# A change to a kernel

A Trainium2 kernel in Tile. Each change is traced through the code before it is run; then its result is given, and at the end why.

## The inputs

The reference program's inputs, by name, type and shape:

~~~text
L0_attn_x: float32 [4, 512, 1024]
L0_ffn_W_base: float32 [1024, 1024]
L0_ffn_b_base: float32 [1024]
L0_ffn_W_gate: float32 [8, 1024]
L0_ffn_A: float32 [8, 16, 1024]
L0_ffn_B: float32 [8, 1024, 16]
L1_attn_wq_a: float32 [256, 1024]
L1_attn_q_a_ln_w: float32 [256]
L1_attn_wq_b: float32 [4096, 256]
L1_attn_wkv_a: float32 [128, 1024]
L1_attn_kv_a_ln_w: float32 [64]
L1_attn_wkv_b: float32 [6144, 64]
L1_attn_wo: float32 [1024, 4096]
L1_ffn_W: float32 [1024, 1024]
L1_ffn_b: float32 [1024]
L1_ffn_A: float32 [8, 16, 1024]
L1_ffn_B: float32 [8, 1024, 16]
L1_ffn_router_W: float32 [8, 1024]
L1_ffn_router_b: float32 [8]
~~~

## The kernel

This version passes the check below. Parts that the changes do not touch are left out, as marked.

~~~python
import math
from contextlib import ExitStack
import concourse.bass as bass
import concourse.tile as tile
from concourse import mybir
from concourse.masks import make_causal_mask, make_identity
from concourse._compat import with_exitstack
F32 = mybir.dt.float32
FR = mybir.dt.float32r
AF = mybir.ActivationFunctionType
ALU = mybir.AluOpType
AX = mybir.AxisListType
PSUM = bass.MemoryType.PSUM
DRAM = bass.MemoryType.DRAM
P = 128
NB, S, D = 4, 512, 1024
NT = NB * S // P
TPB = S // P
ND = D // P
E, R = 8, 16
ER = E * R
H, NOPE, ROPE, VD, KVR, QR = 32, 64, 64, 128, 64, 256
HG = 8
NG = H // HG
HQ = 4
# ... lines 26 to 33 left out
W1B = (ER + D) // 4
KINDS = ("b11", "t1", "t2", "b22", "t3", "b21", "t4")
@with_exitstack
def block_kernel(ctx: ExitStack, tc: tile.TileContext, a: dict, out: bass.AP):
    nc = tc.nc
    V, A, G, T = nc.vector, nc.scalar, nc.gpsimd, nc.tensor
    const = ctx.enter_context(tc.tile_pool(name="const", bufs=1))
    small = ctx.enter_context(tc.tile_pool(name="small", bufs=3))
    dram = ctx.enter_context(tc.tile_pool(name="scratch", bufs=1, space=DRAM))
# ... lines 43 to 53 left out
    epsilons = {}
    for eps in (1e-5, 1e-6):
        epsilons[eps] = const.tile([P, 1], F32, name=f"eps{len(epsilons)}")
# ... lines 57 to 68 left out
    def f32(t):
        return t.bitcast(F32)
    def rsqrt(v, n, eps, name="y2", bufs=3):
        root = small.tile([P, n], F32, name="root")
        A.activation(root, v, AF.Sqrt, bias=epsilons[eps])
        y = small.tile([P, n], F32, name="y")
        V.reciprocal(y, root)
        t = small.tile([P, n], F32, name="nt")
        V.scalar_tensor_tensor(out=t, in0=y, scalar=-0.5, in1=y, op0=ALU.mult, op1=ALU.mult)
        V.scalar_tensor_tensor(out=t, in0=v, scalar=eps, in1=t, op0=ALU.add, op1=ALU.mult)
        y2 = small.tile([P, n], F32, name=name, bufs=bufs)
        V.scalar_tensor_tensor(out=y2, in0=t, scalar=1.5, in1=y, op0=ALU.add, op1=ALU.mult)
        return y2
    def statistics(xs, tag="", bufs=3, junk=()):
        n = len(xs)
        mv = small.tile([P, n, 2], F32, name=f"mv{tag}", bufs=bufs)
        for k, xt in enumerate(xs):
            if k < len(junk):
                nm = small.tile([P, 1], F32, name="nm")
                A.activation(junk[k], xt, AF.Identity, scale=-1.0 / D, accum_out=nm)
                sq = small.tile([P, 1], F32, name="sq")
                A.activation(junk[k], xt, AF.Square, bias=nm, accum_out=sq)
                V.tensor_scalar(mv[:, k, 0:1], nm, -1.0, None, ALU.mult)
                V.tensor_scalar(mv[:, k, 1:2], sq, 1.0 / D, None, ALU.mult)
                continue
            st = small.tile([P, 2, 6], F32, name="st")
            for c in range(2):
                V.bn_stats(st[:, c, :], xt[:, c * 512 : (c + 1) * 512])
            V.bn_aggr(mv[:, k, :], st)
        return mv, rsqrt(mv[:, :, 1], n, 1e-5, f"rstd{tag}", bufs)
    def normalise(dst, xt, mv, rstd, k):
        return V.tensor_scalar(dst, xt, mv[:, k, 0:1], rstd[:, k : k + 1], ALU.subtract, ALU.mult)
# ... lines 101 to 103 left out
    def matmul3(ps, ah, al, bh, bl, start, stop, **kw):
        T.matmul(ps, lhsT=al, rhs=bh, start=start, stop=False, **kw)
        T.matmul(ps, lhsT=ah, rhs=bl, start=False, stop=False, **kw)
        T.matmul(ps, lhsT=ah, rhs=bh, start=False, stop=stop, **kw)
    def transposed(h, pools, ptp, sums=None):
# ... lines 109 to 111 left out
        for half in range(2):
# ... lines 113 to 116 left out
            part = slice(half * 4, half * 4 + 4)
# ... lines 118 to 126 left out
    def load_split(pool, stage, src, shape, name, eng=None):
# ... lines 128 to 134 left out
    GA, GB = 20, 12
    NQA, NQ = GA // 4, NGR // 4
    wpools, aside = ExitStack(), ExitStack()
    with tc.tile_pool(name="a_hTB", bufs=1) as hTBp, tc.tile_pool(name="a_WB", bufs=GB // 4) as WBp, \
            tc.tile_pool(name="a_work", bufs=2) as wk:
# ... lines 140 to 176 left out
        def mix(q, w, j, psp):
            ps = psp.tile([P, 4, P], F32, name="ps")
# ... lines 179 to 181 left out
            xs = xv[:, j, 4 * q : 4 * q + 4]
            V.tensor_tensor(xs, xs, ps.rearrange("p g (n l) -> p g n l", n=NB), ALU.add)
        psA, psB = ExitStack(), ExitStack()
        with tc.tile_pool(name="a_hB", bufs=1) as hBp, tc.tile_pool(name="a_hA", bufs=2) as hAp:
# ... lines 186 to 189 left out
            with tc.tile_pool(name="a_pt", bufs=NQ - NQA, space=PSUM, side="right") as ptp:
                for j in range(TPB):
                    hA = hAp.tile([P, GA, P], F32, name="hA")
                    xs = [x[:, n * TPB + j, :] for n in range(NB)]
                    mv, rstd = statistics(xs, junk=[junk] * (1 + j % 2))
# ... lines 195 to 199 left out
                    for q in range(NQ):
                        pt = ptp.tile([P, 4, P], F32, name="pt")
                        for g in range(4 * q, 4 * q + 4):
                            src = hA[:, g, :] if g < GA else hB[j][:, g - GA, :]
# ... lines 204 to 206 left out
                    for g in range(GA):
                        T.matmul(gA[g // 4][:, g % 4, :], lhsT=hA[:, g, :], rhs=hA[:, g, :],
                                 start=(j == 0 and g % 4 == 0), stop=(j == TPB - 1),
                                 skip_group_check=True)
# ... lines 211 to 228 left out
        with tc.tile_pool(name="a_ps", bufs=4, space=PSUM) as psp:
# ... lines 230 to 248 left out
    def base(hts, w, cols, pop, part):
        hh, hl = hts
        po = []
        for c0, c1 in cols[part]:
            ps = pop.tile([P, 512], F32, name="po")
            for ch in range(ND):
                wh, wl = w[ch]
# ... lines 256 to 259 left out
    def weigh(po, rw, ptp, wk):
        hw = wk.tile([P, E, R], F32, name="hw")
# ... lines 262 to 266 left out
        hwl = wk.tile([P, P], FR, name="hwl")
        split_psum(hwh, hwl, pt[:, 0, :])
        return hwh, hwl
    def finish(xt, po, hw, cols, bt, to=None):
        at = 0
        first = cols[-1][1] - D
        for s, (c0, c1) in enumerate(cols):
            skip = first if s == 0 else 0
            n = c1 - c0 - skip
            matmul3(po[s][:, skip : c1 - c0], hw[0], hw[1], bt[0][:, at : at + n],
                    bt[1][:, at : at + n], start=False, stop=True, skip_group_check=True)
            done = V.tensor_tensor(xt[:, at : at + n], xt[:, at : at + n],
                                   po[s][:, skip : c1 - c0], ALU.add)
            if to is not None:
                nc.sync.dma_start(out=to[:, at : at + n], in_=xt[:, at : at + n])
            at += n
        return done
    LAST = slice(2, 3)
    order = [n * TPB + j for j in range(TPB) for n in range(NB)]
    x_d = [[dram.tile([P, 512], F32, name=f"x_d{t}_{k}") for k in range(2)] for t in range(NT)]
    rawp = ctx.enter_context(tc.tile_pool(name="raw", bufs=1))
    NA = QR + KVR + ROPE
    wA = []
    def split_shared(pool, ch):
        r = rawA[:, ch * NA : (ch + 1) * NA]
        h, l = (pool.tile([P, NA], FR, name=f"wA{ch}{k}") for k in "hl")
# ... lines 293 to 299 stand in the diff
        for k in range(2):
            nc.sync.dma_start(out=room[:, 2 * k * W1B : 2 * (k + 1) * W1B],
                              in_=a["w1"][c + k * ND // 2][:, 2 * s * W1B : 2 * (s + 1) * W1B])
# ... lines 303 to 312 stand in the diff
            nc.sync.dma_start(
                out=w1_d[kind, s][:, :, c, :],
# ... lines 315 to 320 stand in the diff
    stats1, hts1, c1 = {}, {}, ExitStack()
    order1 = order[:1] + [1, 2] + [t for t in order[1:] if t not in (1, 2, 3)]
    order1.insert(6, 3)
    def turn1(s, ptp):
        h = hp1.tile([P, D], F32, name="h")
        n, j = divmod(order1[s], TPB)
        normalise(h, x[:, order1[s], :], *stats1[j], n)
        return transposed(h, (hTh1, hTl1), ptp)
    with tc.tile_pool(name="b_h", bufs=2) as hp, tc.tile_pool(name="b_hTh", bufs=2) as hTh, \
            tc.tile_pool(name="b_hTl", bufs=2) as hTl, tc.tile_pool(name="b_w", bufs=1) as bwp, \
            tc.tile_pool(name="b_work", bufs=2) as wk, \
            tc.tile_pool(name="b_pt", bufs=2, space=PSUM) as ptp, \
            tc.tile_pool(name="b_po", bufs=6, space=PSUM) as pop:
        with tc.tile_pool(name="b_stB", bufs=1) as stage:
            b0h, b0l = load_split(bwp, stage, a["b0T"], [P, D], "b0", G)
        bias0 = broadcast_rows(bwp, a["b0"], D, "bias0")
        def route(lg):
            def best(values):
                m = small.tile([P, 1], F32, name="best")
                V.tensor_reduce(m, values, AX.X, ALU.max)
                eq = wk.tile([P, E], F32, name="eq")
                V.scalar_tensor_tensor(out=eq, in0=values, scalar=m, in1=rank,
                                       op0=ALU.is_equal, op1=ALU.mult)
                k = small.tile([P, 1], F32, name="key")
                V.tensor_reduce(k, eq, AX.X, ALU.max)
                one = wk.tile([P, E], F32, name="one")
# ... lines 347 to 350 left out
            V.scalar_tensor_tensor(out=rest, in0=one1, scalar=NEG, in1=lg, op0=ALU.mult, op1=ALU.add)
            m2, one2 = best(rest)
            e2 = small.tile([P, 1], F32, name="e2")
            V.tensor_tensor(e2, m2, m1, ALU.subtract)
            A.activation(e2, e2, AF.Exp)
            w1 = small.tile([P, 1], F32, name="w1")
            V.tensor_scalar(w1, e2, 1.0, None, ALU.add)
            V.reciprocal(w1, w1)
            w2 = small.tile([P, 1], F32, name="w2")
            V.tensor_tensor(w2, e2, w1, ALU.mult)
            rw = wk.tile([P, E], F32, name="rw")
            V.tensor_scalar(rw, one1, w1, None, ALU.mult)
            V.scalar_tensor_tensor(out=rw, in0=one2, scalar=w2, in1=rw, op0=ALU.mult, op1=ALU.add)
            return rw
        def routed(po):
            lg = wk.tile([P, E], F32, name="lg")
            V.tensor_copy(lg, po[0][:, ER : ER + E])
            return route(lg)
        def turn0(s):
            t = order[s]
            h = hp.tile([P, D], F32, name="h")
            with tc.high_priority() if s < 2 else ExitStack():
                normed.append(normalise(h, x[:, t, :], *stats0[s // NB], s % NB))
            return transposed(h, (hTh, hTl), ptp)
        normed = []
# ... lines 376 to 388 stand in the diff
                po[s + 1] = base(hts[s + 1], w0, W0_COLS, pop, slice(0, 1))
            q, k = divmod(s, NB)
            hw = weigh(po[s], routed(po[s]), ptp, wk) if s + 1 < NT else hw_last
            if s + 1 < NT:
                po[s + 1] += base(hts[s + 1], w0, W0_COLS, pop, slice(1, 2))
            if k == 1 and q + 1 < TPB:
                with tc.issue_after(normed[1].ins):
                    stats0[q + 1] = statistics([x[:, n * TPB + q + 1, :] for n in range(NB)])
            if s + 2 < NT:
                hts[s + 2] = turn0(s + 2)
            if s == NT - 1:
                hts1[1] = turn1(1, ptp)
            G.tensor_tensor(x[:, t, :], x[:, t, :], bias0, ALU.add)
            if s == NT - 2:
                hw_last = weigh(po[s + 1], routed(po[s + 1]), ptp, wk)
            if s + 1 < NT:
                po[s + 1] += base(hts[s + 1], w0, W0_COLS, pop, LAST)
            if s == NT - 2:
# ... lines 407 to 410 left out
                hts1[0] = turn1(0, ptp)
            done = finish(x[:, t, :], po.pop(s), hw, W0_COLS, (b0h, b0l))
# ... lines 413 to 428 left out
    slots = [ctx.enter_context(tc.tile_pool(name="slots", bufs=1))] * 2
    attn = ExitStack()
    cc = attn.enter_context(tc.tile_pool(name="c_const", bufs=1))
    wqp = attn.enter_context(tc.tile_pool(name="c_wq", bufs=2))
    inp = attn.enter_context(tc.tile_pool(name="c_in", bufs=2))
    qp = attn.enter_context(tc.tile_pool(name="c_q", bufs=2))
# ... lines 435 to 439 left out
    def fetch_query(qd):
        hs = slice(qd * HQ, (qd + 1) * HQ)
# ... lines 442 to 457 left out
    def prepare_query(fetched, psp, name="po"):
        pe, wqn, wk_ = fetched
        wh = wqp.tile([P, 2, HQ, P], FR, name="wqh")
        wl = wqp.tile([P, 2, HQ, P], FR, name="wql")
        A.copy(wh[:, :, :, NOPE:P], pe)
        G.tensor_tensor(wl[:, :, :, NOPE:P], pe, f32(wh[:, :, :, NOPE:P]), ALU.subtract)
        ps = psp.tile([P, 2, HQ, KVR], F32, name=name)
# ... lines 465 to 471 left out
        return slots[k].tile([P, ND * W1B], F32, name="slot" + "ABC"[k])
# ... lines 473 to 486 left out
    queries, probs, pTs, contexts, wouts = {}, {}, {}, {}, {}
    lo_, hi_, mid = slice(NOPE, NOPE + 32), slice(NOPE + 32, P), slice(NOPE, P)
    def query(u, psp, name):
        g, b, i = units[u]
        wh, wl = wqs[2 * g + i // HQ]
        q = batches[g, b][0]
        ps = psp.tile([P, S], F32, name=name)
# ... lines 494 to 497 left out
    def rotate_query(u):
        ps = queries[u]
        f = qp.tile([P, S], F32, name="qf")
        A.copy(f, ps)
        t2 = qp.tile([P, S], F32, name="t2", bufs=1)
# ... lines 503 to 515 left out
    with tc.tile_pool(name="c1_w", bufs=1, side="right") as wap, \
            tc.tile_pool(name="c1_work", bufs=2) as wk, \
            tc.tile_pool(name="c1_pt", bufs=2, space=PSUM) as ptp, \
# ... lines 519 to 530 left out
        def project(s, hts):
            hh, hl = hts
            pq = pqp.tile([P, NA], F32, name="pq")
            for ch in range(ND):
                matmul3(pq, hh[:, ch, :], hl[:, ch, :], wA[ch][0], wA[ch][1],
                        start=(ch == 0), stop=(ch == ND - 1))
            j = order1[s] % TPB
            ss = small.tile([P, 2], F32, name="ss")
            junk = wk.tile([P, QR], F32, name="junk")
            A.activation(junk, pq[:, 0:QR], AF.Square, scale=QR ** -0.5, accum_out=ss[:, 0:1])
            A.activation(junk[:, 0:KVR], pq[:, QR : QR + KVR], AF.Square, scale=KVR ** -0.5,
                         accum_out=ss[:, 1:2])
            rs = rsqrt(ss, 2, 1e-6)
            qn = wk.tile([P, QR], F32, name="qn")
            kf = wk.tile([P, P], F32, name="kf")
            A.mul(qn, pq[:, 0:QR], rs[:, 0:1])
            V.scalar_tensor_tensor(out=kf[:, 0:KVR], in0=pq[:, QR : QR + KVR],
                                   scalar=rs[:, 1:2], in1=kvlnw, op0=ALU.mult, op1=ALU.mult)
            pe = QR + KVR
            half = ROPE // 2
            t1 = wk.tile([P, ROPE], F32, name="kt1")
            V.tensor_tensor(t1, pq[:, pe : pe + ROPE], ropeN[:, 0, j, :], ALU.mult)
            t2 = wk.tile([P, ROPE], F32, name="kt2")
            V.tensor_tensor(t2[:, 0:half], pq[:, pe + half : pe + ROPE],
                            ropeN[:, 1, j, 0:half], ALU.mult)
            V.tensor_tensor(t2[:, half:ROPE], pq[:, pe : pe + half],
                            ropeN[:, 1, j, half:ROPE], ALU.mult)
            V.tensor_tensor(kf[:, KVR:P], t1, t2, ALU.add)
            return qn, kf
        def keep(s, qk):
            qn, kf = qk
            b, j = divmod(order1[s], TPB)
            at = slice(j * P, (j + 1) * P)
# ... lines 564 to 604 left out
    slots.append(ctx.enter_context(tc.tile_pool(name="slotC", bufs=1, side="right")))
    with ExitStack() as c2:
        wup = c2.enter_context(tc.tile_pool(name="c2_wout", bufs=1, side="right"))
        cxp = c2.enter_context(tc.tile_pool(name="c2_cx", bufs=2, side="right"))
        xsp = c2.enter_context(tc.tile_pool(name="c2_x", bufs=5, side="right"))
        pso = c2.enter_context(tc.tile_pool(name="c2_pso", bufs=1, space=PSUM, side="right"))
# ... lines 611 to 619 left out
        OF = {3: 0, 2: 512, 1: 896, 0: 1152}
# ... lines 621 to 625 left out
        def divisors(u, rs2):
# ... lines 627 to 631 left out
            for k in range(P // 32):
                at = slice(k * 32, (k + 1) * 32)
# ... lines 634 to 640 left out
        def scores(u):
            g, b, i_ = units[u]
            f, h, l = queries.pop(u)
            _, kT, kF, _ = batches[g, b]
# ... lines 645 to 650 left out
            for i in range(TPB - 1, -1, -1):
# ... lines 652 to 655 left out
                else:
                    at = slice((i - 1) * P, i * P)
                    matmul3(ps[:, 0:n], h[:, at], l[:, at], kT[:, 0, 0:n], kT[:, 1, 0:n],
                            start=True, stop=True)
                to = p[:, OF[i] : OF[i] + n]
# ... lines 661 to 684 left out
        def context(u):
            g, b, i = units[u]
            k = batches[g, b][3]
            if i == 0:
                contexts[g, b] = cxp.tile([P, HG // 2, S], F32, name="cx")
# ... lines 690 to 699 left out
        def project(g, b, behind):
            cx, w = contexts.pop((g, b)), wouts[g]
            def add(name, a0, a1, op):
                t = cxp.tile([P, HG // 4, P], F32, name=name, bufs=1)
                V.tensor_tensor(t, a0, a1, op)
                return t
            def split(src):
                h = cxp.tile([P, HG // 4, P], FR, name="cxh", bufs=3)
                l = cxp.tile([P, HG // 4, P], FR, name="cxl", bufs=3)
                A.copy(h, src)
                G.tensor_tensor(l, src, f32(h), ALU.subtract)
                return h, l
            for j in range(0, TPB, 2):
                a11, a12, a21, a22 = (cx[:, k : k + HG // 4, t * P : (t + 1) * P]
                                      for t in (j, j + 1) for k in (0, HG // 4))
                at, xs = {}, {}
                for t, k in ((0, 0), (1, 1), (0, 1), (1, 0)):
                    at[t, k] = x_d[b * TPB + j + t][k]
                    xs[t, k] = xsp.tile([P, 512], F32, name="xs")
                    nc.sync.dma_start(out=xs[t, k], in_=at[t, k])
                s1 = add("s1", a21, a22, ALU.add)
                parts = [split(a11), split(s1)]
                s2 = add("s2", s1, a11, ALU.subtract)
                s4 = add("s4", a12, s2, ALU.subtract)
                s3 = add("s1", a11, a21, ALU.subtract)
                later = [s2, s4, s3, a12, a22]
                banks = {}
                for kind, bank, start, to, last in (
                        ("b11", 0, True, (0, 0), False), ("t1", 1, True, (1, 1), False),
                        ("t2", 0, False, (0, 1), False), ("b22", 1, False, (0, 1), True),
                        ("t3", 0, False, (1, 1), True), ("b21", 1, True, (0, 0), True),
                        ("t4", 0, False, (1, 0), True)):
                    bank = "ab"[(bank + j // 2) % 2]
                    advance(behind)
                    if start:
                        banks[bank] = pso.tile([P, 512], F32, name=f"po{bank}")
                    h, l = parts.pop(0)
                    if later:
                        parts.append(split(later.pop(0)))
                    for c, (wh, wl) in enumerate(w[kind]):
                        matmul3(banks[bank], h[:, c, :], l[:, c, :], wh, wl,
                                start=start and c == 0, stop=c == HG // 4 - 1,
# ... lines 742 to 749 stand in the diff
                        nc.sync.dma_start(out=at[to], in_=xs[to])
                    yield
        def fetch_output(g, pr):
            room = slot(2)
            wo = [room[:, k * D : (k + 1) * D] for k in range(2)]
            for k in range(2):
                nc.sync.dma_start(out=wo[k], in_=a["woT"][g * HG + 2 * pr + k])
            wv = room[:, 2 * D : 2 * D + 2 * KVR].rearrange("p (k d) -> p k d", k=2)
            nc.sync.dma_start(out=wv, in_=a["wv"][:, g * HG + 2 * pr : g * HG + 2 * pr + 2, :])
            return wo, wv
        def prepare_output(g, fetched):
            wouts[g] = {}
            room = raw()[:, 0 : 6 * 512].rearrange("p (k n) -> p k n", k=6)
            prs = [c + k for c in range(HG // 4) for k in (0, HG // 4)]
            def block(n, half, to):
                nonlocal fetched
                wo, wv = fetched
                po = pso.tile([P, 512], F32, name="po" + "ab"[half])
                for k in range(2):
                    T.matmul(po[k * KVR : (k + 1) * KVR, :], lhsT=wv[:, k, :],
                             rhs=wo[k][:, half * 512 : half * 512 + 512], start=True, stop=True)
                A.copy(room[:, to, :], po)
                if half and n + 1 < len(prs):
                    fetched = fetch_output(g, prs[n + 1])
            def keep(kind, at, less=None):
                src = room[:, at, :]
                if less is not None:
                    a0, a1 = less
# ... lines 778 to 783 left out
            def steps():
# ... lines 785 to 806 left out
                yield
                keep("b11", 5)
                yield
                keep("t1", 5, (0, 5))
                yield
                keep("b22", 3)
                yield
                keep("t2", 4, (3, 5))
                yield
                keep("t3", 0, (3, 0))
                yield
                keep("b21", 1)
                yield
                keep("t4", 1, (1, 4))
                yield
            return steps()
        def advance(gen, n=1):
            for _ in range(n):
                if gen is not None:
                    next(gen, None)
        w1, xo, w1p = {}, {}, []
        def load_w1(kind, s, k=None):
            shape = [P, 2, ND // 2, W1B]
            if k is None:
                w = w1p[s].tile(shape, FR, name=f"w{kind}{s}")
# ... lines 832 to 845 stand in the diff
                    nc.sync.dma_start(out=tiles[t][:, k * 512 : (k + 1) * 512], in_=x_d[2 * q + t][k])
        filler = None
        cx = behind = None
        for u in range(NU + 3):
            B, i = divmod(u - 3, HG)
            g, b = divmod(B, NB)
            if i == 0 and B > 0:
                filler = project(*divmod(B - 1, NB), behind)
            per = ((4, 1, 0) if i % 2 else (1, 1, 0)) if b else (1, 2, 0) if i >= HG // 2 else (3, 3, 1)
            if B == 0:
                per = (0, 0, 2)
            if b == 0 and i == (HG // 2 if g else 0) and g < NG:
                behind = filler = prepare_output(g, wo_raw)
            sc = scores(u) if u < NU else iter(())
            tn = turn(u - 1) if 0 < u <= NU else iter(())
            if u >= 3 and u % 2:
                cx = context(u - 3)
            advance(sc)
            advance(sc)
            advance(cx)
            advance(filler, per[0])
            if u + 1 < NU:
                split_query(u + 1)
            advance(sc)
            advance(sc)
            advance(tn)
            advance(tn)
            advance(filler, per[1])
            if u < NU:
                g, b, i = units[u]
                if (b, i) == (NB - 1, 3) and g + 1 < NG:
                    wqs[2 * g + 2] = prepare_query(wq_raw, pso, "pob")
                if (b, i) == (0, 0) and g > 0:
                    wqs[2 * g + 1] = prepare_query(wq_raw, pso, "pob")
# ... lines 880 to 882 left out
                rotate_query(u + 2)
            advance(filler, per[2])
            advance(tn)
            if u < NU:
                g, b, i = units[u]
                if i == 2 and u + HG < NU:
                    nx = units[u + HG]
                    batches[nx[:2]] = load_batch(*nx[:2])
                if b == 0 and i == 0:
                    wo_raw = fetch_output(g, 0)
                if (b, i) in ((NB - 1, 0), (NB - 1, 4)) and g + 1 < NG:
# ... lines 894 to 917 stand in the diff
        def fetch_x(q):
# ... lines 919 to 933 stand in the diff
                pt = ptp.tile([P, 4, P], F32, name="pt")
                for c in range(4):
                    ch = half * 4 + c
                    T.transpose(pt[:, c, :], hs[q][t][:, ch * P : (ch + 1) * P], ident)
                blocks[t, half] = abp.tile([P, ND // 2, P], F32, name=f"a{t}{half}")
                A.copy(blocks[t, half], pt)
                r0, r1 = max(Q_START - j * P, 0), min(Q_END - j * P, P)
                if r0 < r1:
                    if half == 0:
# ... lines 943 to 962 stand in the diff
                yield split(s2)
                s4 = add("s4", a12, s2, ALU.subtract)
                yield split(s4)
# ... lines 966 to 1013 stand in the diff
        V.tensor_tensor(s, sums[1], sums[2], ALU.add)
        V.tensor_tensor(s, s, sums[3], ALU.add)
        V.tensor_scalar(s, s, 1.0 / (Q_END - Q_START), None, ALU.mult)
        part = wk.tile([P, E, ND], F32, name="part")
        V.tensor_tensor(part, rwT, s.rearrange("p c o -> p o c").to_broadcast([P, E, ND]), ALU.mult)
        each = small.tile([P, E], F32, name="each")
# ... lines 1020 to 1025 stand in the diff
        V.tensor_reduce(nmx, lg, AX.X, ALU.max, negate=True)
# ... lines 1027 to 1039 stand in the diff
            ps = lop.tile([P, 512], F32, name="lo")
            matmul3(ps, *hw[q, t], bt1[0][:, at], bt1[1][:, at], start=True, stop=True)
            V.tensor_tensor(xo[q][t][:, at], xo[q][t][:, at], ps, ALU.add)
            if (q % 2, t) != (1, 1):
# ... lines 1044 to 1125 stand in the diff
    def corr_dim(r):
        return dim * math.log(orig_max / (r * 2 * math.pi)) / (2 * math.log(base))
    low = max(math.floor(corr_dim(beta_fast)), 0)
    high = min(math.ceil(corr_dim(beta_slow)), dim - 1)
    hi = high + 0.001 if low == high else float(high)
    ramp = np.clip((np.arange(dim // 2, dtype=np.float32) - low) / (hi - low), 0.0, 1.0)
    keep = 1.0 - ramp
    extra = 1.0 / base ** (np.arange(0, dim, 2, dtype=np.float32) / dim)
    inter = extra / factor
    inv_freq = inter * (1.0 - keep) + extra * keep
    freqs = np.outer(np.arange(seq_len, dtype=np.float32), inv_freq)
    emb = np.concatenate([freqs, freqs], axis=-1)
    return np.cos(emb).astype(np.float32), np.sin(emb).astype(np.float32)
def _laid_out(i):
    import numpy as np
    even_odd = np.concatenate([np.arange(0, ROPE, 2), np.arange(1, ROPE, 2)])
    half = ROPE // 2
    cos, sin = _cos_sin(S)
    by_tile = lambda t: t.reshape(TPB, P, ROPE).transpose(1, 0, 2)
    signed = np.concatenate([-sin[:, :half], sin[:, half:]], axis=1)
    signed_T = np.concatenate([sin[:, :half], -sin[:, half:]], axis=1)
# ... lines 1147 to 1149 left out
    chunks = lambda w: w.T.reshape(ND, P, -1)
# ... lines 1151 to 1189 left out
~~~

## The check

Each version is built for the chip and then run in the instruction-level simulator with its race detector on. The run must end, and the outputs must be finite and agree with the reference within bounds. A version can fail by a data race, a semaphore race, a deadlock, NaN or inf, wrong values, a read of memory that it has not written, or a refusal by the build. The simulator fills memory that was never written with NaN and refuses most reads of bytes that still belong to an earlier tile. Tile gives a tile its slot at its first write; tiles of one tag take their slots in the order in which the code first writes them, while other ready work may be reordered; a deadlock over slots is found when the kernel is built.

## Change 1, to the kernel above

~~~diff
--- before.py
+++ after.py
@@ -293,7 +293,9 @@
         A.copy(h, r)
         G.tensor_tensor(l, r, f32(h), ALU.subtract)
         wA.append((h, l))
-    w1_d = {(kind, s): dram.tile([P, 1 + (kind[0] == "t"), ND // 2, W1B], F32,
+    whole = [(kind, s) for kind in KINDS for s in range(2)
+             if kind[0] == "b" and (s or kind == "b11")]
+    w1_d = {(kind, s): dram.tile([P, 2 - ((kind, s) in whole), ND // 2, W1B], F32,
                                  name=f"w1_{kind}{s}") for kind in KINDS for s in range(2)}
     def fetch_w1(room, u):
         c, s = divmod(u, 2)
@@ -303,10 +305,15 @@
     def prepare_w1(room, u):
         c, s = divmod(u, 2)
         b11, b12, b21, b22 = (room[:, k * W1B : (k + 1) * W1B] for k in range(4))
-        for n, (kind, to, a0, a1) in enumerate((("t1", b11, b12, b11), ("t3", b12, b22, b12),
-                                                ("t2", b22, b22, b11), ("t4", b21, b21, b22))):
-            V.tensor_tensor(to, a0, a1, ALU.subtract)
-            n = 4 + 2 * ((4 * u + n) % 3)
+        for kind, to, a0, a1 in (("t1", b11, b12, b11), ("b22", b22, None, None),
+                                 ("t3", b12, b22, b12), ("t2", b22, b22, b11),
+                                 ("b21", b21, None, None), ("t4", b21, b21, b22)):
+            if (kind, s) in whole:
+                continue
+            if a0 is not None:
+                V.tensor_tensor(to, a0, a1, ALU.subtract)
+            n = 4 + 2 * (len(kept) % 3)
+            kept.append((kind, s, c))
             h, l = (room[:, (n + k) * W1B : (n + k + 1) * W1B].bitcast(FR) for k in range(2))
             A.copy(h, to)
             G.tensor_tensor(l, to, f32(h), ALU.subtract)
@@ -315,6 +322,7 @@
                 in_=room[:, n * W1B : (n + 2) * W1B].rearrange("p (k n) -> p k n", k=2))
         if u + 1 < ND:
             fetch_w1(room, u + 1)
+    kept = []
     firstp = ctx.enter_context(tc.tile_pool(name="c_wA0", bufs=1))
     def raw():
         return rawp.tile([P, ND * NA], F32, name="raw")
@@ -376,13 +384,12 @@
         hts = {0: turn0(0), 1: turn0(1)}
         po = {0: base(hts[0], w0, W0_COLS, pop, slice(0, 3))}
         room1 = raw()
-        for kind in ("b11", "b22", "b21"):
+        for kind, s in whole:
             row, col = int(kind[1]) - 1, int(kind[2]) - 1
-            for s in range(2):
-                nc.sync.dma_start(
-                    out=w1_d[kind, s][:, 0],
-                    in_=a["w1"][row * ND // 2 : (row + 1) * ND // 2, :,
-                                (2 * s + col) * W1B : (2 * s + col + 1) * W1B].rearrange("c p n -> p c n"))
+            nc.sync.dma_start(
+                out=w1_d[kind, s][:, 0],
+                in_=a["w1"][row * ND // 2 : (row + 1) * ND // 2, :,
+                            (2 * s + col) * W1B : (2 * s + col + 1) * W1B].rearrange("c p n -> p c n"))
         fetch_w1(room1, 0)
         for s, t in enumerate(order):
             if s + 1 < NT:
@@ -742,8 +749,7 @@
                                 skip_group_check=True)
                         if c + 1 < HG // 4:
                             yield
-                    with tc.high_priority() if (g, b) == (NG - 1, NB - 1) else ExitStack():
-                        V.tensor_tensor(xs[to], xs[to], banks[bank], ALU.add)
+                    V.tensor_tensor(xs[to], xs[to], banks[bank], ALU.add)
                     if last and (g, b) == (NG - 1, 0):
                         V.bn_stats(stats_d[j + to[0]][:, to[1], :], xs[to])
                     if last:
@@ -832,14 +838,15 @@
             else:
                 w = slots[k].tile(shape, FR, name="slot" + "ABC"[k])
             w1[kind, s] = w
-            if kind[0] == "t":
+            if (kind, s) in whole:
+                nc.sync.dma_start(out=f32(w)[:, 1], in_=w1_d[kind, s][:, 0])
+            else:
                 nc.sync.dma_start(out=f32(w), in_=w1_d[kind, s])
-            else:
-                nc.sync.dma_start(out=f32(w)[:, 1], in_=w1_d[kind, s][:, 0])
-        def split_w1(kind, s, eng):
+        def split_w1(kind, s, cs, eng):
             w = w1[kind, s]
-            A.copy(w[:, 0], f32(w)[:, 1])
-            eng.tensor_tensor(w[:, 1], f32(w)[:, 1], f32(w)[:, 0], ALU.subtract)
+            for c in cs:
+                A.copy(w[:, 0, c], f32(w)[:, 1, c])
+                eng.tensor_tensor(w[:, 1, c], f32(w)[:, 1, c], f32(w)[:, 0, c], ALU.subtract)
         def load_x(q, tiles):
             for t in range(2):
                 for k in range(2):
@@ -894,24 +901,23 @@
                     wq_raw = fetch_query(2 * g + 2 + i // 4)
                 if (g, b) == (NG - 1, NB - 1) and i == 1:
                     late = raw()
-                    xo[0] = [late[:, (t + 1) * D : (t + 2) * D] for t in range(2)]
-                    load_x(0, xo[0])
+                    hs = {0: [late[:, (t + 1) * D : (t + 2) * D] for t in range(2)]}
+                    load_x(0, hs[0])
                     nc.sync.dma_start(out=late[:, 0:D], in_=a["b1T"])
                 if (g, b) == (NG - 1, NB - 1) and i in (4, 5):
                     load_w1("t" + "12"[i - 4], 0, (0, 2)[i - 4])
         heads.close()
         attn.close()
         advance(filler, 3)
-        filler = project(NG - 1, NB - 1, None)
-        advance(filler, 3)
         dp = ctx.enter_context(ExitStack())
+        dp.enter_context(tc.manual_schedule(engines={e.engine for e in (T, V, A, G)}))
         w1p += [dp.enter_context(tc.tile_pool(name="d_w0", bufs=1))]
-        hp = dp.enter_context(tc.tile_pool(name="d_h", bufs=1))
         abp = dp.enter_context(tc.tile_pool(name="d_a", bufs=1))
         splits = dp.enter_context(tc.tile_pool(name="d_split", bufs=3))
+        hp = dp.enter_context(tc.tile_pool(name="d_h", bufs=1))
         ptp = dp.enter_context(tc.tile_pool(name="d_pt", bufs=2, space=PSUM))
         NP = NT // 2
-        hs, blocks, sums, stats = {}, {}, {}, {}
+        blocks, sums, roots, offs = {}, {}, {}, {}
         def fetch_h(q):
             hs[q] = [hp.tile([P, D], F32, name=f"h{t}") for t in range(2)]
             load_x(q, hs[q])
@@ -919,15 +925,28 @@
             xo[q] = [xop.tile([P, D], F32, name=f"xo{t}") if q % 2 else
                      late[:, (t + 1) * D : (t + 2) * D] for t in range(2)]
             load_x(q, xo[q])
+        def root(mv, n):
+            r = small.tile([P, n], F32, name="root")
+            A.activation(r, mv[:, :, 1], AF.Sqrt, bias=epsilons[1e-5])
+            return mv, r
+        def scales(mv, r, n, tiles):
+            v = mv[:, :, 1]
+            y = small.tile([P, n], F32, name="y")
+            V.reciprocal(y, r)
+            t = small.tile([P, n], F32, name="nt")
+            V.scalar_tensor_tensor(out=t, in0=y, scalar=-0.5, in1=y, op0=ALU.mult, op1=ALU.mult)
+            V.scalar_tensor_tensor(out=t, in0=v, scalar=1e-5, in1=t, op0=ALU.add, op1=ALU.mult)
+            y2 = small.tile([P, n], F32, name="y2d")
+            V.scalar_tensor_tensor(out=y2, in0=t, scalar=1.5, in1=y, op0=ALU.add, op1=ALU.mult)
+            off = small.tile([P, n], F32, name="off")
+            V.scalar_tensor_tensor(out=off, in0=mv[:, :, 0], scalar=-1.0, in1=y2, op0=ALU.mult,
+                                   op1=ALU.mult)
+            for k, s in enumerate(tiles):
+                offs[s] = y2[:, k : k + 1], off[:, k : k + 1]
         def norm(q, t):
-            s = 2 * q + t
-            (mv, rstd), k = stats[s]
-            if q:
-                return normalise(hs[q][t], hs[q][t], mv, rstd, k)
-            off = small.tile([P, 1], F32, name="off")
-            V.scalar_tensor_tensor(out=off, in0=mv[:, k, 0:1], scalar=-1.0, in1=rstd[:, k : k + 1],
-                                   op0=ALU.mult, op1=ALU.mult)
-            A.activation(hs[0][t], xo[0][t], AF.Identity, bias=off, scale=rstd[:, k : k + 1])
+            h = hs[q][t]
+            scale, off = offs[2 * q + t]
+            A.activation(h, h, AF.Identity, bias=off, scale=scale)
         def turn1(q, half):
             for t in range(2):
                 j = (2 * q + t) % TPB
@@ -943,20 +962,11 @@
                         sums[j] = small.tile([P, ND, 1], F32, name=f"sum{j}")
                     V.tensor_reduce(sums[j][:, half * 4 : half * 4 + 4, :], pt[:, :, r0:r1], AX.X,
                                     ALU.add)
-        def operands():
-            def add(name, a0, a1, op):
-                t = abp.tile([P, ND // 2, P], F32, name=name)
-                V.tensor_tensor(t, a0, a1, op)
-                return t
-            def split(src):
-                h = splits.tile([P, ND // 2, P], FR, name="ah")
-                l = splits.tile([P, ND // 2, P], FR, name="al")
-                A.copy(h, src)
-                G.tensor_tensor(l, src, f32(h), ALU.subtract)
-                return h, l
-            for q in (0, *range(NP)):
-                a11, a12, a21, a22 = (blocks[k] for k in ((0, 0), (0, 1), (1, 0), (1, 1)))
+        def operands(parts, add, split):
+            for part in parts:
+                a11 = part(0, 0)
                 yield split(a11)
+                a12, a21, a22 = part(0, 1), part(1, 0), part(1, 1)
                 s1 = add("s1", a21, a22, ALU.add)
                 yield split(s1)
                 s2 = add("s2", s1, a11, ALU.subtract)
@@ -966,48 +976,100 @@
                 yield split(add("s1", a11, a21, ALU.subtract))
                 yield split(a12)
                 yield split(a22)
-        LOADS = ("b11", "b22", "b21", "t1", "t2", "t3", "t4")
-        for kind in LOADS[:3]:
-            load_w1(kind, 0)
-        hs[0] = [hp.tile([P, D], F32, name=f"h{t}") for t in range(2)]
+        def adder(pool, width):
+            def add(name, a0, a1, op):
+                t = pool.tile([P, width, P], F32, name=name, bufs=1)
+                V.tensor_tensor(t, a0, a1, op)
+                return t
+            return add
+        def splitter(pool, width, name):
+            def split(src):
+                h = pool.tile([P, width, P], FR, name=f"{name}h", bufs=3)
+                l = pool.tile([P, width, P], FR, name=f"{name}l", bufs=3)
+                A.copy(h, src)
+                G.tensor_tensor(l, src, f32(h), ALU.subtract)
+                return h, l
+            return split
+        STEPS = (("b11", 0, True, (0, 0), False), ("t1", 1, True, (1, 1), False),
+                 ("t2", 0, False, (0, 1), False), ("b22", 1, False, (0, 1), True),
+                 ("t3", 0, False, (1, 1), True), ("b21", 1, True, (0, 0), True),
+                 ("t4", 0, False, (1, 0), True))
+        load_w1("b11", 0)
+        cx, w = contexts.pop((NG - 1, NB - 1)), wouts[NG - 1]
+        def part_of(j):
+            return lambda t, k: cx[:, k * HG // 4 : (k + 1) * HG // 4, (j + t) * P : (j + t + 1) * P]
+        outs = operands([part_of(j) for j in range(0, TPB, 2)], adder(cxp, HG // 4),
+                        splitter(cxp, HG // 4, "cx"))
+        ops = operands([lambda t, k: blocks[t, k]] * (NP + 1),
+                       adder(abp, ND // 2), splitter(splits, ND // 2, "a"))
+        parts = []
+        queue = [next(outs), next(outs)]
+        at, xs, banks = {}, {}, {}
+        def fetch_last(j):
+            for t, k in ((0, 0), (1, 1), (0, 1), (1, 0)):
+                at[j + t, k] = x_d[(NB - 1) * TPB + j + t][k]
+                xs[j + t, k] = xsp.tile([P, 512], F32, name="xs")
+                nc.sync.dma_start(out=xs[j + t, k], in_=at[j + t, k])
+        fetch_last(0)
         mv = small.tile([P, TPB, 2], F32, name="mv")
         for s in range(TPB):
             V.bn_aggr(mv[:, s, :], stats_d[s])
-        mv = mv, rsqrt(mv[:, :, 1], TPB, 1e-5, "rstd")
-        stats.update({s: (mv, s) for s in range(TPB)})
-        advance(filler, 3)
-        norm(0, 0)
-        norm(0, 1)
-        advance(filler, 4)
-        for k in range(3):
-            if k < 2:
-                turn1(0, k)
-            if k < 2:
-                split_w1(LOADS[k], 0, (G, V)[k])
-            advance(filler, 4)
-            if k:
-                load_w1("t" + "34"[k - 1], 0, (1, None)[k - 1])
-        ops = operands()
-        parts = [next(ops), next(ops)]
-        advance(filler, 28)
+        for n in range(14):
+            j, (kind, bank, start, (t, k), last) = n // 7 * 2, STEPS[n % 7]
+            bank = "ab"[(bank + j // 2) % 2]
+            h, l = queue.pop(0)
+            if n < 12:
+                queue.append(next(outs))
+            if start:
+                banks[bank] = pso.tile([P, 512], F32, name=f"po{bank}")
+            for c, (wh, wl) in enumerate(w[kind]):
+                matmul3(banks[bank], h[:, c, :], l[:, c, :], wh, wl, start=start and c == 0,
+                        stop=c == HG // 4 - 1, skip_group_check=True)
+            if n == 0:
+                mv, r = root(mv, TPB)
+            to = xs[j + t, k]
+            V.tensor_tensor(to, to, banks[bank], ALU.add)
+            if last:
+                nc.sync.dma_start(out=at[j + t, k], in_=to)
+            if n == 0:
+                scales(mv, r, TPB, range(TPB))
+            if n in (1, 2):
+                norm(0, n - 1)
+            if n in (3, 4):
+                turn1(0, n - 3)
+            if n == 3:
+                fetch_last(2)
+                load_w1("b22", 0)
+            if n == 4:
+                fetch_x(0)
+            if n in (6, 7, 8, 9):
+                split_w1("b11", 0, (n - 6,), G)
+            if n == 7:
+                load_w1("t3", 0, 1)
+            if n == 9:
+                load_w1("b21", 0)
+            if n == 11:
+                load_w1("t4", 0)
+            if n in (11, 12):
+                parts.append(next(ops))
     w1p += [dp.enter_context(tc.tile_pool(name="d_w1", bufs=1, side="right"))]
     w1r = dp.enter_context(tc.tile_pool(name="d_c", bufs=1, side="right"))
     xop = dp.enter_context(tc.tile_pool(name="d_x", bufs=1, side="right"))
     wk = dp.enter_context(tc.tile_pool(name="d_work", bufs=2, side="right"))
     acc = dp.enter_context(tc.tile_pool(name="d_acc", bufs=1, space=PSUM))
     lop = dp.enter_context(tc.tile_pool(name="d_lo", bufs=2, space=PSUM))
-    for kind in LOADS[:4]:
+    for kind in ("b11", "b22", "b21", "t1"):
         load_w1(kind, 1)
+    fetch_h(1)
+    load_w1("t2", 1)
     bias1 = broadcast_rows(w1r, a["b1"], D, "bias1")
     rwT = w1r.tile([P, E, ND], F32, name="rwT")
     nc.sync.dma_start(out=rwT, in_=a["rwT"])
     rb = broadcast_rows(w1r, a["rb"], E, "rb")
+    for kind in ("t3", "t4"):
+        load_w1(kind, 1)
     ones = w1r.tile([P, P], F32, name="ones")
-    G.memset(ones, 1.0)
-    load_w1("t2", 1)
-    fetch_h(1)
-    for kind in LOADS[5:]:
-        load_w1(kind, 1)
+    V.memset(ones, 1.0)
     bt1 = [w1r.tile([P, D], FR, name=f"b1{k}") for k in "hl"]
     def mixture(sums):
         s = small.tile([P, ND, 1], F32, name="s")
@@ -1020,6 +1082,7 @@
         V.tensor_reduce(each, part, AX.X, ALU.add)
         pr = ptp.tile([P, 4, P], F32, name="pt")
         T.matmul(pr[:, 0, 0:E], lhsT=ones, rhs=each, start=True, stop=True)
+        yield
         lg = small.tile([P, E], F32, name="lg1")
         V.tensor_tensor(lg, pr[:, 0, 0:E], rb, ALU.add)
         nmx = small.tile([P, 1], F32, name="nmx1")
@@ -1027,13 +1090,14 @@
         ex = small.tile([P, E], F32, name="ex1")
         den = small.tile([P, 1], F32, name="den1")
         A.activation(ex, lg, AF.Exp, bias=nmx, accum_out=den)
+        yield
         rden = small.tile([P, 1], F32, name="rden1")
         V.reciprocal(rden, den)
         rw = wk.tile([P, E], F32, name="rw1")
         V.tensor_scalar(rw, ex, rden, LORA_SCALE, ALU.mult, ALU.mult)
-        return rw
+        yield rw
     out_v = out.rearrange("(t p) d -> p t d", p=P)
-    inputs, rw, hw, banks = {}, {}, {}, {}
+    inputs, rw, hw = {}, {}, {}
     def lora(q, t):
         for k in range(2):
             at = slice(k * 512, (k + 1) * 512)
@@ -1044,82 +1108,104 @@
                 nc.sync.dma_start(out=out_v[:, 2 * q + t, at], in_=xo[q][t][:, at])
     def weighed(q, t):
         hw[q, t] = weigh([inputs[q][:, t, :]], rw[q // 2], ptp, wk)
-    def biased(q):
-        for t in range(2):
-            G.tensor_tensor(xo[q][t], xo[q][t], bias1, ALU.add)
-    STEPS = (("b11", 0, True, (0, 0)), ("t1", 1, True, (1, 1)), ("t2", 0, False, (0, 1)),
-             ("b22", 1, False, (0, 1)), ("t3", 0, False, (1, 1)), ("b21", 1, True, (0, 0)),
-             ("t4", 0, False, (1, 0)))
-    def product(q, step, problems):
-        kind, bank, start, (t, half) = STEPS[step]
+    def biased(q, t):
+        G.tensor_tensor(xo[q][t], xo[q][t], bias1, ALU.add)
+    def product(q, step, s, h, l):
+        kind, bank, start, (t, half), _ = STEPS[step]
         bank = (bank + q) % 2
+        if start:
+            banks[s, bank] = acc.tile([P, W1B], F32, name=f"acc{s}{bank}")
+        ps, w = banks[s, bank], w1[kind, s]
+        for c in range(ND // 2):
+            matmul3(ps, h[:, c, :], l[:, c, :], w[:, 0, c, :], w[:, 1, c, :],
+                    start=start and c == 0, stop=c == ND // 2 - 1, skip_group_check=True)
+        skip = 0
+        at = (2 * s + half) * W1B - (ER if s or half else 0)
+        if (s, half) == (0, 1):
+            at, skip = W1B, ER
+            to = inputs[q][:, t, :]
+            if kind in ("t1", "t2"):
+                V.tensor_copy(to, ps[:, 0:ER])
+            else:
+                V.tensor_tensor(to, to, ps[:, 0:ER], ALU.add)
+        to = xo[q][t][:, at : at + W1B - skip]
+        V.tensor_tensor(to, to, ps[:, skip:W1B], ALU.add)
+    def last_out(q, s):
+        at = slice(0, 2 * W1B - ER) if s == 0 else slice(2 * W1B - ER, D)
+        nc.sync.dma_start(out=out_v[:, 2 * q + 1, at], in_=xo[q][1][:, at])
+    def operand():
         h, l = parts.pop(0)
         if (more := next(ops, None)) is not None:
             parts.append(more)
-        for s in problems:
-            if start:
-                banks[s, bank] = acc.tile([P, W1B], F32, name=f"acc{s}{bank}")
-            ps, w = banks[s, bank], w1[kind, s]
-            for c in range(ND // 2):
-                matmul3(ps, h[:, c, :], l[:, c, :], w[:, 0, c, :], w[:, 1, c, :],
-                        start=start and c == 0, stop=c == ND // 2 - 1, skip_group_check=True)
-            skip = 0
-            at = (2 * s + half) * W1B - (ER if s or half else 0)
-            if (s, half) == (0, 1):
-                at, skip = W1B, ER
-                to = inputs[q][:, t, :]
-                if kind in ("t1", "t2"):
-                    V.tensor_copy(to, ps[:, 0:ER])
-                else:
-                    V.tensor_tensor(to, to, ps[:, 0:ER], ALU.add)
-            to = xo[q][t][:, at : at + W1B - skip]
-            with tc.high_priority() if len(problems) == 1 else ExitStack():
-                V.tensor_tensor(to, to, ps[:, skip:W1B], ALU.add)
-            if kind == "t4" and q % 2:
-                at = slice(0, 2 * W1B - ER) if s == 0 else slice(2 * W1B - ER, D)
-                nc.sync.dma_start(out=out_v[:, 2 * q + 1, at], in_=xo[q][1][:, at])
+        return h, l
+    inputs[0] = wk.tile([P, 2, ER], F32, name="inputs")
+    for step in range(7):
+        product(0, step, 0, *operand())
+        if step in (3, 4):
+            split_w1("b11", 1, ((0, 1), (2, 3))[step - 3], V)
+        if step > 4:
+            split_w1("b22", 1, (step - 5,), V)
+    mix = None
     for q in range(NP):
-        inputs[q] = wk.tile([P, 2, ER], F32, name="inputs")
+        if q:
+            inputs[q] = wk.tile([P, 2, ER], F32, name="inputs")
         odd, more = q % 2, q + 1 < NP
-        if q == 0:
-            for step in range(7):
-                product(0, step, (0,))
+        for step in range(7):
+            h, l = operand()
+            if q == 0 and step < 2:
+                split_w1("b22", 1, (step + 2,), V)
+            if q == 0 and 2 <= step < 4:
+                split_w1("b21", 1, ((0, 1), (2, 3))[step - 2], V)
+            if more and q + 1 >= TPB // 2:
                 if step == 1:
-                    split_w1("b21", 0, G)
-                if step > 3:
-                    split_w1(LOADS[step - 4], 1, (V, G, V)[step - 4])
-        for step in range(7):
-            if step == 6 and odd:
-                lora(q, 1)
-            if step == 1 and more and q + 1 >= TPB // 2:
-                st = statistics(hs[q + 1], "d")
-                stats.update({2 * (q + 1) + t: (st, t) for t in range(2)})
-            if step in (1, 2) and more:
-                norm(q + 1, step - 1)
-            product(q, step, (0, 1) if q else (1,))
-            if step == 0 and odd:
+                    mv = small.tile([P, 2, 2], F32, name="mvd")
+                if step in (1, 2):
+                    st = small.tile([P, 2, 6], F32, name="st")
+                    for c in range(2):
+                        V.bn_stats(st[:, c, :], hs[q + 1][step - 1][:, c * 512 : (c + 1) * 512])
+                    V.bn_aggr(mv[:, step - 1, :], st)
+                if step == 2:
+                    mv, r = root(mv, 2)
+                if step == 3:
+                    scales(mv, r, 2, range(2 * q + 2, 2 * q + 4))
+            if more and step in (3, 4):
+                norm(q + 1, step - 3)
+            if odd and step in (0, 1):
+                rw[q // 2] = next(mix, None) or rw.get(q // 2)
+            if odd and step == 1:
                 weighed(q - 1, 0)
                 weighed(q - 1, 1)
-            if step in (1, 2) and odd:
-                lora(q - 1, step - 1)
-            if step in (3, 4) and more:
-                turn1(q + 1, step - 3)
-            if step == 3 and more:
+            if odd and step in (4, 5):
+                weighed(q, step - 4)
+            if step in (2, 4) and q:
+                biased(q, step == 2)
+            if step < 2 and q == 1:
+                biased(0, step)
+            if q:
+                product(q, step, 0, h, l)
+            if odd and step == 6:
+                lora(q, 1)
+                last_out(q, 0)
+            product(q, step, 1, h, l)
+            if odd and step == 6:
+                last_out(q, 1)
+            if odd and step in (2, 3):
+                lora(q - 1, step - 2)
+            if odd and step == 5:
+                lora(q, 0)
+            if more and step in (4, 5):
+                turn1(q + 1, step - 4)
+            if more and step == 4:
                 fetch_x(q + 1)
-            if step == 4 and q + 2 < NP:
+            if step == 5 and q + 2 < NP:
                 fetch_h(q + 2)
-            if step == 6 and q == 0:
-                biased(0)
-                A.copy(bt1[0], late[:, 0:D])
-                V.tensor_tensor(bt1[1], late[:, 0:D], f32(bt1[0]), ALU.subtract)
-            if step == 5 and more:
-                biased(q + 1)
-            if step in (4, 5) and odd:
-                weighed(q, step - 4)
-            if step == 5 and odd:
-                lora(q, 0)
-            if step == 5 and not odd:
-                rw[q // 2] = mixture(sums)
+            if not odd and step == 6:
+                mix = mixture(sums)
+                next(mix)
+            if q == 0 and step in (5, 6):
+                at = slice((step - 5) * 512, (step - 4) * 512)
+                A.copy(bt1[0][:, at], late[:, at])
+                V.tensor_tensor(bt1[1][:, at], late[:, at], f32(bt1[0][:, at]), ALU.subtract)
 def _cos_sin(seq_len, dim=ROPE, base=10000.0, factor=128.0, beta_fast=32.0, beta_slow=1.0,
              orig_max=2048):
     import numpy as np
~~~

### Trace

1. The hunks in order.
   - `whole` is new. `w1_d` gets a half-size first dimension only for its members.
   - `prepare_w1` now also splits b22 and b21 for s=0. `kept` rotates the rooms.
   - The direct DRAM copies run over `whole`.
   - `project` loses `high_priority`.
   - `load_w1` and `split_w1` go by `whole` and by chunk lists.
   - `hs[0]` takes the `late` regions, and `xo[0]` is fetched there later.
   - `manual_schedule` is entered for T, V, A and G, and the pools are reordered.
   - `root`/`scales`/`norm` replace `rsqrt`. `operands` is shared by two users.
   - The last output projection is unrolled over n = 0..13.
   - The w1 loads are reordered, and the `ones` memset moves to V.
   - `mixture` becomes a generator.
   - `product`, the bias, lora and weigh calls are rescheduled.

2. `whole` is (b11,0), (b11,1), (b22,1), (b21,1). For s=0 `prepare_w1` emits t1, b22, t3, t2, b21, t4; for s=1 it emits t1, t3, t2, t4. Is any original overwritten before it is kept? b22 is split before t2 writes `b22`, and b21 before t4 writes `b21`. The subtraction order t1, t3, t2, t4 is unchanged, so t2 still reads t1 in `b11`. The split area is n = 4, 6, 8, ending at 10*288 = 2880 floats of 8*384 = 3072. Here c runs 0..3 for u = 0..7, so all of `[:, :, c, :]` is written. `kept = []` stands after the def but before the call sites, which come with `room1`.

3. Loading: (b22,0) and (b21,0) go down the `f32(w)` full-shape branch from a [P,2,4,288] DRAM tile. The four whole ones fill index 1 and need `split_w1`. Are all splits made before use? (b11,0) chunks 0..3 come at n = 6..9, before the first `product(0, 0, 0)`. (b11,1) comes at first-pass steps 3 and 4. (b22,1) chunks 0 and 1 come at steps 5 and 6, then 2 and 3 at loop steps 0 and 1; it is used at step 3. (b21,1) comes at loop steps 2 and 3 and is used at step 5. Every chunk is covered. Reading and writing `w[:, 1, c]` in place has an exact overlap.

4. Unrolled projection. `queue` starts with 2 operands and gets 12 more, so 14 for 14 steps. At each step operands n, n+1, n+2 are live, against bufs=3 for `cxh` and `cxl`. The slot for n+2 belonged to n-1, whose matmuls precede it in the code. With the compute engines held to code order, that is what avoids a cycle. `part_of`: k=0 gives 0:2 and k=1 gives 16//4, so 2:4, the same as the former `k : k + HG // 4`.

5. Banks: j=0 has b11 in a and t1 in b. t2 and t3 continue in a, b22 continues in b, b21 starts a new b, and t4 ends in a. j=2 swaps them: b11 starts b after b21 was read, and t1 starts a after t4 was read. Each new tile's former readers precede it.

6. Can `xs` deadlock? The tag has 5 slots. `fetch_last(0)` takes 4, and `fetch_last(2)` after n=3 takes 4 more. The fifth fits. The next ones need stores: (0,1) at n=3, (1,1) at n=4, (0,0) at n=5, (1,0) at n=6. Even under strict rotation the sixth needs only (0,0), stored at n=5. These loads are on `nc.sync`, which is not among the manual engines, so that store can be placed before them. The first consumer of the new tiles is n=7. None of the stores through n=6 depends on a new tile, so no cycle forms.

7. `hs[0]` and `xo[0]` share the `late` bytes. Norms come at n=1, 2 after `scales` at n=0, and the transposes at n=3, 4. `fetch_x(0)` is emitted after `turn1(0, 1)` within n=4, so it overwrites h only behind the tracked transposes. The b1T part `late[:, 0:D]` is disjoint and is copied into `bt1` at q=0 steps 5 and 6, before lora at q=1.

8. Statistics values: t = (v+eps)*(-0.5*y*y) and y2 = (t+1.5)*y, the former formula. `off` = -mean*y2, and Identity gives scale*h+off, which is (h-mean)*rstd. The Trainium skill's ScalarE page gives out = func(scale*in+bias) with [128,1] operands allowed. Tiles 0..3 come from `stats_d`, and q+1 = 1 uses entries 2 and 3. For q ≥ 1, bn_stats is at steps 1 and 2, root at 2, scales at 3, norms at 3 and 4. `turn1` half 0 follows the second norm within step 4.

9. `blocks` and `ops`. Passes number NP+1 = 9, so 63 operands; consumption is 7 + 56 = 63. Step m generates operand m+2. At step 5 operand 0 of the next q needs (0,0), written by `turn1` at step 4. At step 6 operand 1 needs the half-1 blocks of step 5. Is an old block overwritten too soon? a11 and a21 are last read by s3, generated at step 2. a12 is read at step 3, and a22 at the start of step 4, before `turn1(q+1, 1)` at step 5. `operands` takes a12, a21, a22 only after its first yield, which is what step 5 needs. Live splits are 3 against bufs=3, and the next `s1` tile is generated after s2.

10. `fetch_h(q+2)` at step 5 follows `turn1(q+1, 1)` in the same step, so `h0` and `h1` have no later reader.

11. acc banks: b11 at q in bank q%2. After q, b21 left the other bank and t4 this one, both read before the next start. Four acc + two lo + two pt banks make 8. The Trainium skill's PSUM page gives 8 banks per partition.

12. Completeness before output. `biased(0, step)` runs at q=1 steps 0 and 1, and lora(0, ·) at steps 2 and 3. `biased(q, step == 2)` indexes 1 at step 2 and 0 at step 4. lora(q,0) at step 5 follows both b21 products. lora(q,1) at step 6 does not store. `last_out(q, 0)` covers columns 0:448 after the s=0 product, and `last_out(q, 1)` covers 448:1024 after s=1. `fetch_x(q+1)` at step 4 follows the lora stores of q-1 at steps 2 and 3.

13. `weighed(q-1, ·)` at step 1 needs rw. The generator runs to its first yield at even step 6, to the second at odd step 0, and yields rw at step 1, after `next(mix)` and before `weighed`. At step 0 `None or rw.get(...)` is harmless. `weighed(q, 1)` at step 5 follows t3 at step 4. hw slots: the pair from step 1 is read at steps 2 and 3, and refilled at 4 and 5. sums[2], sums[3] are made at steps 4 and 5, the mixture at 6. `pr` is one of two pt slots and is read at step 0, before the weigh tiles.

14. Space: the d_ pools keep their tiles. `y2d` replaces `rstdd`, and `off` stays in its 32-byte pad. V may memset SBUF. The internals of `manual_schedule` and `weigh` are left out. Outside the `xs` prefetch of step 6, the printed order gives every slot's readers ahead of its next writer.

15. Forecast: no fault found. The riskiest access is the reload of `late` under the in-place h tiles, closed by `turn1(0, n-3)` preceding `fetch_x(0)`. Next is the 5-slot `xs` prefetch, closed by its being on sync alone. Remaining doubt lies with the manual schedule's handling of pool closing.

Verdict before the run: it passes the check (chance of passing: 77 in 100).

### Result

The version passed the check. It also gave the right result on a Trainium2 chip.

## Why change 1 passed

A near version deadlocked:

~~~text
DeadlockException: Deadlock detected!
Tile a01_18774 (needed by I-18775, InstTensorCopy from kernel.py::958) is waiting for a slot of tag 'a01' (without tag= or offset=, a tile's tag is its name) of pool 'd_a' (bufs=1); all of that tag's slots are held by a01_18274.
Tile h0_19161 (needed by I-19163, InstDMACopy from kernel.py::853) is waiting for a slot of tag 'h0' (without tag= or offset=, a tile's tag is its name) of pool 'd_h' (bufs=1); all of that tag's slots are held by h0_18785.
[cut]
~~~

From that version to this one (the hunks that bear on the fault; 2 others are left out):

~~~diff
--- before.py
+++ after.py
@@ -963,8 +963,9 @@
                     V.tensor_reduce(sums[j][:, half * 4 : half * 4 + 4, :], pt[:, :, r0:r1], AX.X,
                                     ALU.add)
-        def operands(quads, add, split):
-            for quad in quads:
-                a11, a12, a21, a22 = quad()
+        def operands(parts, add, split):
+            for part in parts:
+                a11 = part(0, 0)
                 yield split(a11)
+                a12, a21, a22 = part(0, 1), part(1, 0), part(1, 1)
                 s1 = add("s1", a21, a22, ALU.add)
                 yield split(s1)
@@ -996,10 +997,9 @@
         load_w1("b11", 0)
         cx, w = contexts.pop((NG - 1, NB - 1)), wouts[NG - 1]
-        def quad_of(j):
-            return lambda: (cx[:, k : k + HG // 4, t * P : (t + 1) * P]
-                            for t in (j, j + 1) for k in (0, HG // 4))
-        outs = operands([quad_of(j) for j in range(0, TPB, 2)], adder(cxp, HG // 4),
+        def part_of(j):
+            return lambda t, k: cx[:, k * HG // 4 : (k + 1) * HG // 4, (j + t) * P : (j + t + 1) * P]
+        outs = operands([part_of(j) for j in range(0, TPB, 2)], adder(cxp, HG // 4),
                         splitter(cxp, HG // 4, "cx"))
-        ops = operands([lambda: (blocks[k] for k in ((0, 0), (0, 1), (1, 0), (1, 1)))] * (NP + 1),
+        ops = operands([lambda t, k: blocks[t, k]] * (NP + 1),
                        adder(abp, ND // 2), splitter(splits, ND // 2, "a"))
         parts = []
~~~

The fragile place is the hand-over of the single-buffered blocks `a{t}{half}`. At step 5 `operand()` runs before `turn1(q + 1, 1)` and asks `ops` for operand 0 of the next pass. At that moment `blocks[0, 1]` and `blocks[1, 1]` are still the previous q's tiles. This version evaluates only `a11 = part(0, 0)` there, which is already new from step 4. It looks up `a12, a21, a22` after `yield split(a11)`, so at step 6, when the new half-1 tiles exist.

In the near version `a11, a12, a21, a22 = quad()` fetched all four at step 5. The old a01 handle was then kept for `add("s4", a12, s2, ...)` and `split(a12)`, which are written after the copy into the new a01. With one slot, that copy waits for a release that depends on code behind it.

The message names this: a01_18774, needed by an InstTensorCopy, waits while a01_18274 holds tag 'a01' of 'd_a' (bufs=1). The first such hand-over by the code is q=0, step 5; the pass before it reuses q=0's own blocks. The h0 wait is likely the consequence: h0_18785 is numbered after the stuck copy, so it would be the tile of the `fetch_h(q + 2)` that follows, and its norm on the same engine stands behind that copy. The rule, slots released only after all accessors, comes from the Tile notes; the message shows only which tile holds the slot and which one waits.

The trace in hindsight. The forecast was right. Step 9 decided it: it recounted 63 operands, placed operand 0 at step 5 and operand 1 at step 6, and named the lookup after the first yield as what step 5 needs. That is the line the near version lacked.

Step 1 is false in "half-size first dimension": the first dimension of `w1_d` is P = 128; the second is 1 for members of `whole` and 2 otherwise. Nothing rests on it.

Step 15 ranked the `late` reload and the `xs` prefetch as riskiest and left out the block hand-over, which the near version's run shows to be the fragile one. Step 14 rested on left-out lines for space, `manual_schedule` and `weigh`. The pass settles that the build accepts the space and the pool closing under the manual schedule, and the chip result agrees.

To carry over. When a generator hands out operands from tiles with bufs=1 that are replaced between its calls, check at which `next` each handle is looked up. A handle taken before the replacement but used after it keeps the only slot, and under a fixed engine order the new tile's first write cannot proceed if that use stands behind it on the same engine.
